# A change to a kernel

A Trainium2 kernel in Tile for eight cores. Each change is traced through the code before it is run; then its result is given, and at the end why.

## The inputs

From the reference program:

~~~python
kernel_name = 'mk_cond_seq_d2_seqx_r4_d69f15'
~~~

The reference program's inputs, by name, type and shape, before any split over the cores:

~~~text
x: bfloat16 [16, 256, 256]
cond_1024: bfloat16 [16, 256]
condB_cfgscale: bfloat16 [16]
L0_cond_norm_in_w: bfloat16 [256]
L0_cond_pre_w: bfloat16 [256, 256]
L0_cond_harm_w: bfloat16 [256, 16]
L0_cond_harm_b: bfloat16 [256]
L0_cond_style_w: bfloat16 [256, 256]
L0_cond_merge_w: bfloat16 [256, 512]
L0_cond_merge_b: bfloat16 [256]
L0_cond_ffn_w1: bfloat16 [1024, 256]
L0_cond_ffn_b1: bfloat16 [1024]
L0_cond_ffn_w2: bfloat16 [256, 1024]
L0_cond_ffn_b2: bfloat16 [256]
L0_cond_norm_out_w: bfloat16 [256]
L1_cond_W_ada: bfloat16 [256, 256]
L1_cond_b_ada: bfloat16 [256]
L1_cond_ln1_g: bfloat16 [256]
L1_cond_ln1_b: bfloat16 [256]
L1_cond_Wqkv: bfloat16 [3072, 256]
L1_cond_qn_g: bfloat16 [64]
L1_cond_qn_b: bfloat16 [64]
L1_cond_kn_g: bfloat16 [64]
L1_cond_kn_b: bfloat16 [64]
L1_cond_Wout: bfloat16 [256, 1024]
L1_cond_mlp_g: bfloat16 [256]
L1_cond_mlp_b: bfloat16 [256]
L1_cond_Wgate: bfloat16 [8, 256]
L1_cond_fc1s: bfloat16 [8, 1024, 256]
L1_cond_b1s: bfloat16 [8, 1024]
L1_cond_fc2s: bfloat16 [8, 256, 1024]
L1_cond_b2s: bfloat16 [8, 256]
~~~

## The kernel

This version passes the check below. Parts that the changes do not touch are left out, as marked.

~~~python
import numpy as np
import ml_dtypes
import concourse.bass as bass
from concourse import mybir
from concourse.libnrt import ArmIdentity, get_fabric
F32 = mybir.dt.float32
F16 = mybir.dt.float16
BF = mybir.dt.bfloat16
AF = mybir.ActivationFunctionType
OP = mybir.AluOpType
AX = mybir.AxisListType
ENG = mybir.EngineType
GROUPS = [list(range(8))]
CORES = ("core_a", "core_b", "hbm")
NPASS = 6
CAP = 96
NPC = 4
LAG = 8
RATE = 1
ND = 1
PACE = (1, 1, 1, 2, 2, 3)
def input_shard_spec():
    return {
        "x": (CORES, None, None),
        "cond_1024": (CORES, None),
        "condB_cfgscale": (CORES,),
        "L1_cond_fc1s": (CORES, None, None),
        "L1_cond_fc2s": (CORES, None, None),
        "L0_cond_ffn_w1": (CORES, None),
        "L0_cond_ffn_w2": (None, CORES),
        "L1_cond_Wout": (None, CORES),
    }
def _bf(a):
    return np.ascontiguousarray(a).astype(ml_dtypes.bfloat16)
def _consts():
    p = np.arange(128)
    ident = np.eye(128, dtype=np.float32)
    cent = np.eye(128, dtype=np.float32) - (p[:, None] // 64 == p[None, :] // 64) / 64.0
    T = 256
# ... lines 40 to 68 left out
    maskr = ((p % 16)[:, None] == np.arange(16)[None, :]).astype(np.float16)
    return _bf(cb1), _bf(cb2), _bf(selT.reshape(16, -1)), np.ascontiguousarray(cf), np.ascontiguousarray(maskr)
def kernel(tc, ins, outs):
    nc = tc.nc
    out = outs[0]
    PE, ACT, DVE, POOL, SP = nc.tensor, nc.scalar, nc.vector, nc.gpsimd, nc.sync
# ... lines 75 to 80 left out
    with tc.sbuf_pool(name="keep", bufs=1) as kp:
        def K(shape, dt, name):
            return kp.tile(shape, dt, name=name)
        CB1 = K([128, cb1_np.shape[1]], BF, "CB1")
        CB2 = K([128, cb2_np.shape[1]], BF, "CB2")
        CF = K([128, cf_np.shape[1]], F32, "CF")
        MR = K([128, 16], F16, "MR")
        b2all = K([8, 256], BF, "b2all")
        EXPO = K([128, 3], F32, "EXPO")
        E6, E5, ONE = EXPO[:, 0:1], EXPO[:, 1:2], EXPO[:, 2:3]
        VB = K([128, 24], F32, "VB")
        B1S = K([128, 64], F32, "B1S")
        tok = K([128, 4, 264], F32, "tok")
        gme = K([128, 8, 4], F32, "gme")
        gmx = K([128, 8, 4], F32, "gmx")
        gm = gme[:].rearrange("p e n -> p n e")
        WALL = K([128, 8, 4096], BF, "WALL")
        tokn = K([128, 4, 256], BF, "tokn")
        IDB, ONES, HST = CB1[:, 0:128], CB1[:, 640:768], CB1[0:16, 768:1024]
        FOLD = CB1[:, 128:640].rearrange("p (k t) -> p k t", k=2)
        CENT, TRI = CB2[:, 0:128], CB2[:, 128:256]
        SEL = CB2[:, 256:416]
        IOTAB = CB2[:, 416 : 416 + CAP]
        IDF, THR0, CPS, STEP = CF[:, 0:128], CF[:, 128:129], CF[:, 129 : 129 + NPASS], CF[:, 129 + NPASS : 129 + 2 * NPASS]
        SLOT = CF[0:CAP, 129 + 2 * NPASS : 130 + 2 * NPASS]
        B1, B2, BADA, LG, LB, MG, MLB = VB[:, 0:8], VB[:, 8:10], VB[:, 10:12], VB[:, 12:14], VB[:, 14:16], VB[:, 16:18], VB[:, 18:20]
        QB = VB[:, 20:21]
        fpool = tc.sbuf_pool(name="fr", bufs=1)
        fp = fpool.__enter__()
        fwork = tc.sbuf_pool(name="fw", bufs=2)
        wk = [fwork.__enter__()]
        front = tc.psum_pool(name="ps", bufs=1)
        ps = front.__enter__()
        share = {
            "aTa": "a", "q0": "a", "aTb": "b", "q1": "b", "LA": "c", "k0": "c", "LB": "d", "k1": "d",
# ... lines 116 to 118 left out
        def T(shape, dt, name):
            return fp.tile(shape, dt, name=name, tag=share.get(name, name))
        def W(shape, dt, tag, bufs=None):
            return wk[0].tile(shape, dt, name=tag, tag=tag, bufs=bufs)
        def A(shape=(128, 512), dt=F32):
            return ps.tile(list(shape), dt, name="A", tag="A", bufs=6)
# ... lines 125 to 135 left out
        SELT = SELTt[:].rearrange("p (t m) -> p t m", t=16)
        xt = T([128, 4, 256], BF, "xt")
        def vec(eng, tile_, row, key, n):
            eng.dma_start(out=tile_[row : row + n, :], in_=ins[key][:].rearrange("(c p) -> c p", p=128))
        def row(eng, dst, key):
            eng.dma_start(out=dst, in_=ins[key][:].rearrange("(o d) -> o d", o=1))
        def load_w(eng, name, key, ot, inn, pat="(t p) i -> p t i"):
            t = T([128, ot, inn], BF, name)
            eng.dma_start(out=t[:], in_=ins[key].rearrange(pat, p=128))
            return t
        TABLE = "natural_log_exp_and_others"
        ACT.preload_act_table_set(TABLE)
# ... lines 148 to 150 left out
        for _ in range(6):
            PE.matmul(pe_up[:], lhsT=sE[:, 0:128], rhs=sE[:], start=True, stop=True)
        for t_ in wrow + [b2row, SELTt]:
            DVE.memset(t_[:], 0.0)
# ... lines 155 to 200 left out
        def evac(dst, src, eng=None, scale=None, bias=None):
# ... lines 202 to 204 left out
            if eng == "v":
# ... lines 206 to 209 left out
                elif scale is None:
                    DVE.tensor_scalar(dst, src, bias, None, OP.add)
                else:
                    DVE.tensor_scalar(dst, src, scale, bias, OP.mult, OP.add)
            else:
                if scale is None and bias is None:
                    ACT.copy(dst, src)
                else:
                    ACT.activation(dst, src, AF.Identity, bias=0.0 if bias is None else bias, scale=1.0 if scale is None else scale)
        def transpose_rows(dst, src, ot, kc, scale=None, rhs=None, t0=0, eng=None):
            step = 8 if rhs is None else 4
            for c in range(kc):
                for g in range(0, ot, step):
                    n = min(step, ot - g)
                    pt = A([128, n, 128], BF if rhs is None else F32)
                    for i in range(n):
                        blk = src[:, t0 + g + i, c * 128 : (c + 1) * 128]
                        if rhs is None:
                            PE.transpose(pt[:, i, :], blk, IDB)
                        else:
                            PE.matmul(pt[:, i, :], lhsT=blk, rhs=rhs, start=True, stop=True)
                    evac(dst[:, c, g * 128 : (g + n) * 128], pt[:].rearrange("p n o -> p (n o)"), eng, scale=None if scale is None else scale(c))
                    yield
        def transpose_cols(dst, src, kc):
            for g in range(0, kc, 4):
                n = min(4, kc - g)
                pt = A([128, n, 256], BF)
                for i in range(n):
                    for o in range(2):
                        PE.transpose(pt[:, i, o * 128 : (o + 1) * 128], src[:, o, (g + i) * 128 : (g + i + 1) * 128], IDB)
                evac(dst[:, g : g + n, 0:256], pt[:])
                yield
        def rsqrt(dst, src, eps_, op=OP.add, tmp=None):
            tmp = dst if tmp is None else tmp
            if op == OP.max:
                DVE.tensor_scalar(tmp, src, eps_, None, op)
                ACT.activation(tmp, tmp, AF.Ln)
            else:
                ACT.activation(tmp, src, AF.Ln, bias=(E6 if eps_ == 1e-6 else E5)[0 : tmp.shape[0], :])
            ACT.activation(dst, tmp, AF.Exp, scale=-0.5)
        DVE.memset(EXPO[:, 0:1], 1e-6)
        DVE.memset(EXPO[:, 1:2], 1e-5)
        DVE.memset(EXPO[:, 2:3], 1.0)
        XR = T([128, 2, 264], BF, "XR")
        WGT = XR[:, :, 256:264]
        DVE.memset(XR[:], 0.0)
        VA = T([128, 10], F32, "VA")
        COND, NIW, HB, NOW = VA[:, 0:4], VA[:, 4:6], VA[:, 6:8], VA[:, 8:10]
# ... lines 258 to 263 left out
        SH1 = T([128, 8, 520], BF, "SH1")
        SH2 = T([128, 8, 1032], BF, "SH2")
        condT = T([128, 2, 2], BF, "condT")
        tgb = T([128, 2, 2], BF, "tgb")
# ... lines 268 to 271 left out
        FS = T([128, 4096], BF, "FS")
        def prep_gate():
            ph = A([16, 256], BF)
            for o in range(2):
                PE.transpose(ph[:, o * 128 : (o + 1) * 128], harm[:, o, :], IDB)
            hwT = T([16, 256], BF, "hwT")
            DVE.tensor_copy(hwT[:], ph[:])
# ... lines 279 to 282 left out
            for c in range(2):
                PE.matmul(pg[:, c, :], lhsT=hwT[:, c * 128 : (c + 1) * 128], rhs=HST, start=True, stop=True)
            yield from transpose_rows(preT, pre_n, 2, 2, scale=lambda c: NIW[:, c : c + 1], eng="v")
            for c in range(2):
# ... lines 287 to 292 left out
        def prep_dir():
            yield from transpose_rows(styT, sty_n, 2, 2, eng="v")
            ptg = A([128, 2, 2], F32)
            for m in range(2):
                for c in range(2):
                    PE.matmul(ptg[:, m, :], lhsT=styT[:, c, m * 128 : (m + 1) * 128], rhs=condT[:, c, :], start=(c == 0), stop=(c == 1))
            DVE.tensor_copy(tgb[:], ptg[:])
            ACT.activation(tsqb[:], ptg[:], AF.Square)
            ACT.activation(sg[:], condT[:], AF.Exp, scale=-1.0)
            prep_xr()
            yield
        def prep_target():
            pts = A([128, 2], F32)
            for c in range(2):
                PE.matmul(pts[:], lhsT=ONES, rhs=tsqb[:, c, :], start=(c == 0), stop=(c == 1))
            rsqrt(rnt[:], pts[:], 1e-24, OP.max, rnt[:])
            DVE.tensor_scalar(cfgh[:], cfgb[:], 2.0, -2.0, OP.min, OP.max)
            DVE.tensor_scalar(cfgh[:], cfgh[:], 0.5, None, OP.mult)
            DVE.tensor_scalar(omc[:], cfgh[:], -1.0, 1.0, OP.mult, OP.add)
            DVE.scalar_tensor_tensor(rnt[:], rnt[:], -1.0, cfgh[:], OP.mult, OP.mult)
            yield
        def prep_row():
            for b in range(2):
                pr = A([1, 256], F32)
                for c in range(2):
                    PE.matmul(pr[:], lhsT=tgb[:, c, b : b + 1], rhs=mrgT[:, 2 + c, :], start=(c == 0), stop=(c == 1))
                ACT.copy(wrow[b][0:1, :], pr[:])
            yield
        def prep_xr():
            pw = A([128, 2, 8], BF)
            for c in range(2):
                PE.transpose(pw[:, c, :], wg_n[:, c * 128 : (c + 1) * 128], IDB[0:8, 0:8])
            for c in range(2):
                DVE.tensor_copy(XR[:, c, c * 128 : (c + 1) * 128], IDB)
            DVE.tensor_copy(XR[:, :, 256:264], pw[:])
        def prep_share():
            p1 = A([128, 4, 128], BF)
            for c in range(2):
                PE.transpose(p1[:, c, :], w1p[:, c * 128 : (c + 1) * 128], IDB)
            for o in range(2):
                PE.transpose(p1[:, 2 + o, :], w2p[:, o, :], IDB)
            for c in range(2):
                ACT.activation(OWN1[:, c * 128 : (c + 1) * 128], p1[:, c, :], AF.Copy, scale=NOW[:, c : c + 1])
            ACT.copy(OWN1[:, 256:512], p1[:, 2:4, :].rearrange("p n o -> p (n o)"))
            pg = A([128, 8], F32)
            for c in range(2):
# ... lines 339 to 341 left out
        def prep_share2():
            pq = A([128, 4, 128], F32)
            for i in range(2):
                for c in range(2):
                    PE.matmul(pq[:, 2 * i + c, :], lhsT=qkvp[:, i, c * 128 : (c + 1) * 128], rhs=CENT, start=True, stop=True)
            evac(OWN2[:, 0:512], pq[:].rearrange("p n o -> p (n o)"), "s")
            p2 = A([128, 4, 128], BF)
            for c in range(2):
                PE.transpose(p2[:, c, :], qkvp[:, 2, c * 128 : (c + 1) * 128], IDB)
            for o in range(2):
                PE.transpose(p2[:, 2 + o, :], wop[:, o, :], IDB)
            ACT.copy(OWN2[:, 512:1024], p2[:].rearrange("p n o -> p (n o)"))
            po = A([128, 8], F32)
            for c in range(2):
                PE.matmul(po[:], lhsT=wop[:, c, :], rhs=WGT[:, c, :], start=(c == 0), stop=(c == 1))
            DVE.tensor_copy(OWN2[:, 1024:1032], po[:])
            with tc.collective(replica_groups=GROUPS, shared_outs=[SH1[:], SH2[:]], sems=2) as cc:
                i0 = cc.remote_dma_broadcast_einops(SH1[:], OWN1[:], remote_sem=cc.sems[0], repeat="R p f -> S p R f")
                i1 = cc.remote_dma_broadcast_einops(SH2[:], OWN2[:], remote_sem=cc.sems[1], repeat="R p f -> S p R f")
                cc.wait_inc(cc.sems[0], i0, acquire=[SH1[:]])
                cc.wait_inc(cc.sems[1], i1, acquire=[SH2[:]])
            yield
        def prep_ffn():
            pvb = A([128, 22], BF)
            PE.transpose(pvb[:], vpb[:], IDB[0:22, 0:22])
            DVE.tensor_copy(VB[:, 0:22], pvb[:])
            b2c = T([128, 2], BF, "b2c")
            DVE.tensor_copy(b2c[:], B2)
            pb2 = A([1, 8], F32)
            for c in range(2):
                PE.matmul(pb2[:], lhsT=b2c[:, c : c + 1], rhs=WGT[:, c, :], start=(c == 0), stop=(c == 1))
            DVE.tensor_copy(b2row[0:1, 256:264], pb2[:])
            yield
        def prep_shift():
            DVE.tensor_scalar(sg[:], sg[:], 1.0, None, OP.add)
            DVE.reciprocal(sg[:], sg[:])
            sil = T([128, 2, 2], BF, "sil")
# ... lines 379 to 385 left out
            lbb = T([128, 2], F32, "lbb")
            DVE.tensor_tensor(lbb[:], LB, BADA, OP.add)
            for m in range(2):
                DVE.tensor_scalar(sh[:, m, :], psh[:, m, :], lbb[:, m : m + 1], None, OP.add)
            yield
        def prep_gains():
            v_ = SELTt[0:16, 0:1024].rearrange("p (a d) -> p a d", d=64)
            for i in range(2):
                DVE.tensor_tensor(v_, v_, gains[:, i : i + 1, :].broadcast_to([16, 16, 64]), OP.mult)
            DVE.tensor_scalar(VB[:, 22:23], QB, VB[:, 21:22], 0.125, OP.mult, OP.mult)
            yield
        def prep_out():
            pvc = A([128, 64], BF)
            PE.transpose(pvc[:], vpc[:], IDB[0:64, 0:64])
            DVE.tensor_copy(B1S[:], pvc[:])
            yield
        def prep_fs(q):
            pt = A([128, 8, 128], BF)
            for i in range(8):
                if q < 2:
                    PE.transpose(pt[:, i, :], f1_n[:, i, q * 128 : (q + 1) * 128], IDB)
                else:
                    PE.transpose(pt[:, i, :], f2_n[:, i % 2, ((q - 2) * 4 + i // 2) * 128 : ((q - 2) * 4 + i // 2 + 1) * 128], IDB)
            yield
            DVE.tensor_copy(FS[:, q * 1024 : (q + 1) * 1024], pt[:].rearrange("p n o -> p (n o)"))
            yield
        def prep_expert():
            with tc.collective(replica_groups=GROUPS, shared_outs=[WALL[:]], sems=1) as cc:
                i0 = cc.remote_dma_broadcast_einops(WALL[:], FS[:], remote_sem=cc.sems[0], repeat="R p f -> S p R f")
                cc.wait_inc(cc.sems[0], i0, acquire=[WALL[:]])
        def background():
            pv = A([128, 10], BF)
            PE.transpose(pv[:], vpa[:], IDB[0:10, 0:10])
            DVE.tensor_copy(VA[:], pv[:])
            DVE.tensor_copy(condT[:].rearrange("p c b -> p b c"), COND.rearrange("p (b c) -> p b c", b=2))
# ... lines 421 to 450 left out
        def fill(n):
            for _ in range(n):
                done.add(next(bg, "end"))
        def need(name):
            while name not in done:
                fill(1)
        QA, QBB, QC, QD = (T([128, 2, 2, 512], BF, n) for n in ("LA", "LB", "LC", "LD"))
# ... lines 458 to 461 left out
        HB_ = (slice(0, 256), slice(256, 512))
        def lead():
# ... lines 464 to 474 left out
            for c in range(2):
                for j in range(4):
                    PE.transpose(px[:, c, j * 128 : (j + 1) * 128], xt[:, j, c * 128 : (c + 1) * 128], IDB)
            evac(xT[:], px[:], "v")
            for b in range(2):
# ... lines 480 to 483 left out
                evac(fT[:, :, HB_[b]], pf[:], "v" if b else "s")
                if not b:
                    fill(1)
            need("gate")
# ... lines 488 to 504 left out
            sc = W([128, 512], F32, "sc", 1)
            oms = W([128, 512], BF, "oms", 1)
            for b in range(2):
                DVE.tensor_scalar(rg[:, HB_[b]], pqs[:, HB_[b]], 1e-24, None, OP.max)
# ... lines 509 to 515 left out
            for b in range(2):
                h = HB_[b]
                DVE.scalar_tensor_tensor(sc[:, h], pd[:, h], rnt[:, b : b + 1], rg[:, h], OP.mult, OP.mult)
                DVE.tensor_scalar(oms[:, h], sc[:, h], omc[:, b : b + 1], None, OP.add)
                DVE.tensor_tensor(u[:, :, h], gT[:, :, h], oms[:, h].rearrange("p (o t) -> p o t", o=1).broadcast_to([128, 2, 256]), OP.mult)
            need("target")
            for b in range(2):
                DVE.tensor_scalar(sE[0:1, HB_[b]], sc[0:1, HB_[b]], -1.0, cfgh[0:1, b : b + 1], OP.mult, OP.add)
            for m in range(2):
                for c in range(2):
# ... lines 526 to 532 left out
            for m in range(2):
                PE.matmul(pr[:], lhsT=ONES, rhs=ysq[:, m, :], start=(m == 0), stop=(m == 1))
            ry = W([128, 512], BF, "oms", 1)
            ryf = W([128, 512], F32, "rg", 1)
            for b in range(2):
# ... lines 538 to 556 left out
        ZR = T([128, 2, 8, 2, 2, 1], F32, "ZR")
        redo = {}
        late = []
        def chain(b):
            x1, st, mv = (T([128, 2, w], F32, f"{n}{b}") for n, w in (("x1", 264), ("st", 6), ("mv", 2)))
            r1 = T([128, 2], F32, f"r1{b}")
            hn = T([128, 2, 256], BF, f"hn{b}")
            for n in range(2):
                pn = A([128, 264], F32)
                tt = slice(b * 256 + n * 128, b * 256 + (n + 1) * 128)
                PE.matmul(pn[:], lhsT=ONES, rhs=b2row[:], start=True, stop=False)
                for c in range(2):
                    PE.matmul(pn[:], lhsT=xT[:, c, tt], rhs=XR[:, c, :], start=False, stop=False)
# ... lines 570 to 574 left out
                DVE.bn_aggr(mv[:, n, :], st[:, n, :])
                evac(x1[:, n, :], pn[:], "s")
            rsqrt(r1[:], mv[:, :, 1], 1e-5)
            for n in range(2):
                DVE.tensor_scalar(hn[:, n, :], x1[:, n, 0:256], mv[:, n, 0:1], r1[:, n : n + 1], OP.subtract, OP.mult)
            yield 1
            hT = T([128, 2, 256], BF, f"hT{b}")
            phn = A([128, 2, 256], BF)
            for c in range(2):
                for n in range(2):
                    PE.transpose(phn[:, c, n * 128 : (n + 1) * 128], hn[:, n, c * 128 : (c + 1) * 128], IDB)
            for c in range(2):
                evac(hT[:, c, :], phn[:, c, :], "v", scale=LG[:, c : c + 1], bias=sh[:, c, b : b + 1])
            yield 1
            qh = T([128, 8, 256], BF, f"q{b}")
            kh = T([128, 8, 256], BF, f"k{b}")
            def qk(tp):
                return (qh if tp < 4 else kh)[:, 2 * (tp % 4) : 2 * (tp % 4) + 2, :]
            pvar = [None, None]
            sqs = []
            rB = [T([128, 256], BF, f"rB{i}{b}") for i in range(2)]
            def variance(tp):
                j = tp // 4
                if tp % 4 == 0:
                    pvar[j] = ps.tile([128, 256], F32, name="V", tag="V", bufs=2)
                for i in range(2):
                    t = 2 * (tp % 4) + i
                    PE.matmul(pvar[j][:], lhsT=SEL[:, 30 - 2 * t : 158 - 2 * t], rhs=sqs[tp][:, i, :], start=(t == 0), stop=(t == 7))
                if tp % 4 == 3:
                    rBf = W([128, 256], F32, "rBf", 1)
                    rsqrt(rB[j][:], pvar[j][:], 1e-5, tmp=rBf[:])
            def scale_pair(tp):
                pb = A([128, 2, 256])
                for i in range(2):
                    PE.matmul(pb[:, i, :], lhsT=SELT[:, 2 * tp + i, :], rhs=rB[tp // 4][:], start=True, stop=True)
                v_ = qk(tp)
                DVE.tensor_tensor(v_, pb[:], v_, OP.mult)
                if tp < 4:
                    DVE.tensor_scalar(v_, v_, VB[:, 22:23], None, OP.add)
            for tp in range(8):
                wo_ = 0 if tp < 4 else 256
                pq = A([128, 2, 256])
                for i in range(2):
                    m = (tp % 4) * 2 + i
                    for c in range(2):
                        PE.matmul(pq[:, i, :], lhsT=SH2[:, m, wo_ + c * 128 : wo_ + (c + 1) * 128], rhs=hT[:, c, :], start=(c == 0), stop=(c == 1))
                evac(qk(tp), pq[:], "s")
                sq = W([128, 2, 256], BF, "sq", 4)
# ... lines 623 to 631 left out
            variance(6)
            vS = T([128, 2, 16, 66], BF, f"vS{b}")
            POOL.memset(vS[:, :, :, 64:66], 1.0)
            for n in range(2):
                for hf in range(2):
                    pvv = A([128, 8, 64], F32)
                    for c in range(2):
                        PE.matmul(pvv[:].rearrange("p (r h) d -> p r (h d)", r=4), lhsT=hT[:, c, n * 128 : (n + 1) * 128], rhs=SH2[:, 4 * hf : 4 * hf + 4, 512 + c * 128 : 640 + c * 128], start=(c == 0), stop=(c == 1))
                    evac(vS[:, n, hf * 8 : (hf + 1) * 8, 0:64], pvv[:])
                    if not n:
                        if not hf:
                            variance(7)
                        else:
                            scale_pair(1)
                    else:
                        if not hf:
                            scale_pair(4)
                        else:
                            scale_pair(5)
                    yield 1
            oS = T([128, 2, 1024], BF, f"oS{b}")
            Ps = {}
            oT = T([128, 8, 256], BF, f"oT{b}")
            pw_ = []
            def flip_oT(t0):
                pt = A([128, 2, 256], BF)
                for t in range(2):
                    for n in range(2):
                        PE.transpose(pt[:, t, n * 128 : (n + 1) * 128], oS[:, n, (t0 + t) * 128 : (t0 + t + 1) * 128], IDB)
                evac(oT[:, t0 : t0 + 2, :], pt[:], "v" if t0 % 4 else "s")
            def project(t0):
                for n in range(2):
                    if t0 == 0:
                        pw_.append(A([128, 264], F32) if b else ps.tile([128, 264], F32, name="V", tag="V", bufs=2))
                    for t in range(t0, t0 + 2):
                        PE.matmul(pw_[n][:], lhsT=oT[:, t, n * 128 : (n + 1) * 128], rhs=SH2[:, t, 768:1032], start=(t == 0), stop=(t == 7))
            def attend(t):
                s = [A([128, 2, 256]) for _ in range(2)]
                for mt in range(2):
                    for hh in range(2):
                        PE.matmul(
                            s[hh][:, mt, :],
                            lhsT=kh[hh * 64 : hh * 64 + 64, t, mt * 128 : (mt + 1) * 128],
                            rhs=qh[hh * 64 : hh * 64 + 64, t, :],
                            start=True, stop=True,
                        )
                P = W([128, 2, 2, 256], BF, "P", 5)
                for hh in range(2):
                    ACT.activation(P[:, hh], s[hh][:], AF.Exp)
                Ps[t] = P
            def weigh(t):
                P = Ps[t]
                po = A([128, 2, 2, 66], F32)
                for nt in range(2):
                    for hh in range(2):
                        for mt in range(2):
                            PE.matmul(
                                po[:, nt, hh, :],
                                lhsT=P[:, hh, mt, nt * 128 : (nt + 1) * 128],
                                rhs=vS[:, mt, 2 * t + hh, :],
                                start=(mt == 0), stop=(mt == 1),
                            )
                rz = ZR[:, b, t]
                DVE.reciprocal(rz, po[:, :, :, 64:65])
                for nt in range(2):
                    DVE.tensor_tensor(
                        oS[:, nt, t * 128 : (t + 1) * 128].rearrange("p (h d) -> p h d", h=2),
                        po[:, nt, :, 0:64], rz[:, nt].broadcast_to([128, 2, 64]), OP.mult)
            for t in range(8):
                attend(t)
                if t < 2:
                    scale_pair(t + 2)
                    scale_pair(t + 6)
                yield 1
                if t:
                    weigh(t - 1)
                    yield 1
            for t0 in (0, 2, 4):
                flip_oT(t0)
            weigh(7)
            if b:
                zin = W([128, 64], F32, "sc", 1)
                zc = T([128, 1], BF, "zc")
                zv = ZR[:].rearrange("p b t n h o -> p (b t n h o)")
                DVE.tensor_scalar(zin[:], zv, 1e-20, None, OP.is_ge)
                DVE.scalar_tensor_tensor(zin[:], zv, 1e20, zin[:], OP.is_le, OP.mult, accum_out=zc[:])
            yield 1
            def residual():
                for n in range(2):
                    DVE.tensor_tensor(tok[:, 2 * b + n, 256:264], pw_[n][:, 256:264], x1[:, n, 256:264], OP.add)
                if b:
                    late[:] = [(pw_[n], x1) for n in range(2)]
                    return
                for n in range(2):
                    DVE.tensor_tensor(tok[:, n, 0:256], pw_[n][:, 0:256], x1[:, n, 0:256], OP.add)
                token_stats(0)
                token_stats(1)
            project(0)
            project(2)
            flip_oT(6)
            if b:
                pzc = A([1, 1])
                PE.matmul(pzc[:], lhsT=zc[:], rhs=ONES[:, 0:1], start=True, stop=True)
                DVE.tensor_copy(zint[:], pzc[:])
            project(4)
            project(6)
            residual()
            def exact():
                for h in range(16):
                    t, r = h // 2, slice(h % 2 * 64, h % 2 * 64 + 64)
                    for n in range(2):
                        s = A([128, 256])
                        PE.matmul(s[:], lhsT=qh[r, t, n * 128 : (n + 1) * 128], rhs=kh[r, t, :], start=True, stop=True)
                        m = W([128, 1], F32, "xm")
                        DVE.tensor_reduce(m[:], s[:], AX.X, OP.max)
                        DVE.tensor_scalar(m[:], m[:], -1.0, None, OP.mult)
                        P = W([128, 256], BF, "jk")
                        ACT.activation(P[:], s[:], AF.Exp, bias=m[:])
                        pt = A([128, 2, 128], BF)
                        for i in range(2):
                            PE.transpose(pt[:, i, :], P[:, i * 128 : (i + 1) * 128], IDB)
                        PT = W([128, 2, 128], BF, "oms", 1)
                        ACT.copy(PT[:], pt[:])
                        po = A([128, 66])
                        for i in range(2):
                            PE.matmul(po[:], lhsT=PT[:, i, :], rhs=vS[:, i, h, :], start=(i == 0), stop=(i == 1))
                        rz = W([128, 1], F32, "xz")
                        DVE.reciprocal(rz[:], po[:, 64:65])
                        DVE.tensor_scalar(oS[:, n, h * 64 : h * 64 + 64], po[:, 0:64], rz[:], None, OP.mult)
                for t0 in (0, 2, 4, 6):
                    flip_oT(t0)
                pw_.clear()
                for t0 in (0, 2, 4, 6):
                    project(t0)
                residual()
            redo[b] = exact
            yield 1
        def gating():
            def rest(n):
                DVE.tensor_tensor(tok[:, 2 + n, 0:256], late[n][0][:, 0:256], late[n][1][:, n, 0:256], OP.add)
            L = tok[:, :, 256:264]
            token_scale(0)
            token_norm(0, POOL, 0, 1)
            mx = W([128, 4, 1], F32, "mx", 1)
            DVE.tensor_reduce(mx[:], L, AX.X, OP.max)
            ge = W([128, 4, 8], F32, "ge", 1)
            DVE.tensor_tensor(ge[:], L, mx[:].broadcast_to([128, 4, 8]), OP.subtract)
            ACT.activation(ge[:], ge[:], AF.Exp)
            gs = W([128, 4, 1], F32, "gs", 1)
            rest(0)
            DVE.tensor_reduce(gs[:], ge[:], AX.X, OP.add)
            DVE.reciprocal(gs[:], gs[:])
            DVE.tensor_tensor(gm, ge[:], gs[:].broadcast_to([128, 4, 8]), OP.mult)
            POOL.tensor_copy(gmx[:], gme[:])
            rest(1)
            token_stats(2)
            token_stats(3)
            token_norm(0, DVE, 1, 2)
        zint = K([1, 1], mybir.dt.int32, "zint")
        tst = K([128, 4, 6], F32, "tst")
        tmv = K([128, 4, 2], F32, "tmv")
        trs = K([128, 4], F32, "trs")
        def token_stats(n):
            DVE.bn_stats(tst[:, n, :], tok[:, n, 0:256])
            DVE.bn_aggr(tmv[:, n, :], tst[:, n, :])
        def token_scale(b):
            tb = slice(2 * b, 2 * b + 2)
            rsqrt(trs[:, tb], tmv[:, tb, 1], 1e-5)
        def token_norm(b, eng=DVE, lo=0, hi=2):
            for n in range(2 * b + lo, 2 * b + hi):
                eng.tensor_scalar(tokn[:, n, :], tok[:, n, 0:256], tmv[:, n, 0:1], trs[:, n : n + 1], OP.subtract, OP.mult)
        order = tc.manual_schedule(engines={ENG.PE, ENG.Activation, ENG.DVE})
        order.__enter__()
        lead()
        c0, c1 = chain(0), chain(1)
        ahead = behind = 0
        live0 = live1 = True
        next(c0)
        next(c1)
        next(c0)
        next(c1)
        while live0 or live1:
            if live0:
                u = next(c0, "end")
                live0 = u != "end"
                ahead += u == 1
                fill(RATE)
            if (ahead >= LAG or not live0) and live1:
                live1 = next(c1, "end") != "end"
                ahead -= 1
                behind += 1
                fill(RATE)
        need("expert")
        order.__exit__(None, None, None)
        good = nc.values_load(zint[:], min_val=0, max_val=8192)
        with tc.If(good > 8191, preferred_fallthrough_block=True) as cmp:
            with tc.manual_schedule(engines={ENG.PE, ENG.Activation, ENG.DVE}):
                gating()
        with cmp.Else():
            for b in range(2):
                redo[b]()
            gating()
        order = tc.manual_schedule(engines={ENG.PE, ENG.Activation, ENG.DVE})
        order.__enter__()
        token_scale(1)
        front.__exit__(None, None, None)
        fwork.__exit__(None, None, None)
        fpool.__exit__(None, None, None)
        with (
            tc.sbuf_pool(name="bk", bufs=1, reuse_waits="tile") as bp,
            tc.sbuf_pool(name="bw", bufs=2, reuse_waits="tile") as bw,
            tc.psum_pool(name="pt", bufs=1, reuse_waits="tile") as pq2,
        ):
            wk[0] = bw
            def Q(shape, dt=F32):
                return pq2.tile(list(shape), dt, name="Q", tag="Q", bufs=3)
            def T(shape, dt, name):
                return bp.tile(shape, dt, name=name)
            VT = T([128, 8, 4], F32, "VT")
            VR = T([128, 4, 8, 16], F32, "VR")
            THR = T([128, 8], F32, "THR")
            every = T([128, 8, 4, 256], BF, "every")
            wal = [WALL[:, e] for e in range(8)]
            with tc.collective(replica_groups=GROUPS, shared_outs=[VT[:], THR[:], every[:]], sems=2 + NPC) as cc:
                i0 = cc.remote_dma_broadcast_einops(VT[:], gmx[:], remote_sem=cc.sems[0], rearrange="R P S F -> S P R F")
                def bank(i, shape=(128, 2, 256)):
                    return pq2.tile(list(shape), F32, name=f"acc{i}", tag=f"acc{i}", bufs=1)
                y0 = bank(0)
                V16 = bank(1, (128, 512))
                tokT = T([128, 2, 512], BF, "tokT")
                yd = [[(y0, 0), (y0, 1)]]
                def H():
                    return pq2.tile([128, 512], F32, name="H", tag="H", bufs=3)
                def token_flip(b):
                    pt = Q([128, 2, 256], BF)
                    for c in range(2):
                        for n in range(2):
                            PE.transpose(pt[:, c, n * 128 : (n + 1) * 128], tokn[:, 2 * b + n, c * 128 : (c + 1) * 128], IDB)
                    for c in range(2):
                        evac(tokT[:, c, HB_[b]], pt[:, c, :], "s", scale=MG[:, c : c + 1], bias=MLB[:, c : c + 1])
                def hidden(e, g, b, m0, nm):
                    ph_ = H()
                    for i in range(nm):
                        for c in range(2):
                            PE.matmul(ph_[:, i * 256 : (i + 1) * 256], lhsT=wal[e][:, c * 1024 + (m0 + i) * 128 : c * 1024 + (m0 + i + 1) * 128], rhs=tokT[:, c, HB_[b]], start=(c == 0), stop=(c == 1))
                    for i in range(nm):
                        ACT.activation(g[:, m0 + i, HB_[b]], ph_[:, i * 256 : (i + 1) * 256], AF.Gelu_apprx_tanh, bias=B1S[:, e * 8 + m0 + i : e * 8 + m0 + i + 1])
                def outer(e, g, n, k):
                    t_, i_ = yd[e][n]
                    PE.matmul(t_[:, i_, :], lhsT=g[:, k, n * 128 : (n + 1) * 128], rhs=wal[e][:, 2048 + k * 256 : 2048 + (k + 1) * 256], start=(k == 0), stop=(k == 7))
                def dense():
                    g = T([128, 8, 512], BF, "gd")
                    for m in range(0, 8, 2):
                        hidden(0, g, 0, m, 2)
                        yield
                    for m in range(0, 8, 2):
                        hidden(0, g, 1, m, 2)
                        yield
                        for k in range(4):
                            outer(0, g, m // 4, (m % 4) * 2 + k)
                        yield
                    y1 = pq2.tile([128, 2, 256], F32, name="H", tag="H", bufs=3)
                    yd[0] += [(y1, 0), (y1, 1)]
                    for n in (2, 3):
                        for k in range(8):
                            outer(0, g, n, k)
                            if k % 4 == 3:
                                yield
                dn = dense()
                def pace(n):
                    for _ in range(n):
                        next(dn, None)
# ... lines 904 to 916 left out
                for k in range(NPASS):
# ... lines 918 to 921 left out
                    pc = Q([128, 16])
                    PE.matmul(pc[:], lhsT=cnt[:].broadcast_to([128, 128]), rhs=MR[:], start=True, stop=True)
                    jn = W([128, 16], F32, "jn")
                    DVE.scalar_tensor_tensor(base[:, k + 1 : k + 2], base[:, k : k + 1], part[:, k : k + 1], CPS[:, k : k + 1], OP.add, OP.add)
                    DVE.scalar_tensor_tensor(jn[:], pc[:], 512.0, STEP[:, k : k + 1].broadcast_to([128, 16]), OP.is_ge, OP.mult, accum_out=part[:, k + 1 : k + 2])
                DVE.tensor_tensor(thr[:], base[:, NPASS : NPASS + 1], part[:, NPASS : NPASS + 1], OP.add)
                i1 = cc.remote_dma_broadcast_einops(THR[:], thr[:], remote_sem=cc.sems[1], repeat="R p f -> S p (R f)")
                cc.wait_inc(cc.sems[1], i1, acquire=[THR[:]])
# ... lines 930 to 935 left out
                ppos = Q([128, 4, 8])
                PE.matmul(ppos[:], lhsT=TRI, rhs=mskb[:], start=True, stop=False)
                for n in range(1, 4):
                    PE.matmul(ppos[:, n:4], lhsT=ONES, rhs=mskb[:, 0 : 4 - n], start=False, stop=(n == 3))
# ... lines 940 to 947 left out
                def stage_s(e, pos=pos):
                    S = W([128, 4, CAP], BF, "S1", 4)
                    DVE.tensor_tensor(S[:], IOTAB.rearrange("p (o s) -> p o s", o=1).broadcast_to([128, 4, CAP]), pos[:, :, e : e + 1].broadcast_to([128, 4, CAP]), OP.is_equal)
                    Ss[e] = S
                def stage_t(e):
                    ST = W([CAP, 512], BF, "ST", 4)
                    DVE.tensor_scalar(ST[:], posB[:, e], SLOT, None, OP.is_equal)
                    STs[e] = ST
                def stage_a(e, pos=pos, flip=False):
                    if e not in Ss:
                        stage_s(e, pos)
                    S = Ss[e]
# ... lines 960 to 964 left out
                    for c in range(2):
                        DVE.tensor_scalar(xs[:, c, :], px_[:, c, :], MG[:, c : c + 1], MLB[:, c : c + 1], OP.mult, OP.add)
                    xsT[e] = xs
                    if not flip:
                        return
                    pst = Q([CAP, 4, 128], BF)
                    for n in range(4):
                        PE.transpose(pst[:, n, :], S[:, n, :], IDB)
                    ST = W([CAP, 512], BF, "ST", 4)
                    ACT.copy(ST[:], pst[:].rearrange("p n t -> p (n t)"))
                    STs[e] = ST
                def stage_b(e):
                    g = W([128, 8, CAP], BF, "hg", 2)
                    for hf in range(2):
                        ph_ = pq2.tile([128, 4, CAP], F32, name="H", tag="H", bufs=3)
                        for i in range(4):
                            m = hf * 4 + i
                            for c in range(2):
                                PE.matmul(ph_[:, i, :], lhsT=wal[e][:, c * 1024 + m * 128 : c * 1024 + (m + 1) * 128], rhs=xsT[e][:, c, :], start=(c == 0), stop=(c == 1))
                        hb = W([128, 4, CAP], F32, "hb", 2)
                        DVE.tensor_tensor(hb[:], ph_[:], B1S[:, e * 8 + hf * 4 : e * 8 + hf * 4 + 4].rearrange("p (m o) -> p m o", o=1).broadcast_to([128, 4, CAP]), OP.add)
                        ACT.activation(g[:, hf * 4 : hf * 4 + 4, :], hb[:], AF.Gelu_apprx_tanh)
                    hg[e] = g
                def stage_c(e):
                    py_ = Q([CAP, 257])
                    for k in range(8):
                        PE.matmul(py_[:, 0:256], lhsT=hg[e][:, k, :], rhs=wal[e][:, 2048 + k * 256 : 2048 + (k + 1) * 256], start=(k == 0), stop=(k == 7))
                    for n in range(4):
                        PE.matmul(py_[:, 256:257], lhsT=Ss[e][:, n, :], rhs=gmb[:, n, e : e + 1], start=(n == 0), stop=(n == 3))
                    wsl = W([CAP, 1], F32, "wsl", 2)
                    DVE.tensor_copy(wsl[:], py_[:, 256:257])
                    Y = W([CAP, 256], BF, "Y", 2)
                    evac(Y[:], py_[:, 0:256], "v" if e % 2 else "s", scale=wsl[:])
                    return Y
                def stage_d(e, Y, window=0):
                    if window:
                        for i in range(2):
                            pm = Q([128, 2, 256])
                            for n in range(2):
                                PE.matmul(pm[:, n, :], lhsT=STs[e][:, (2 * i + n) * 128 : (2 * i + n + 1) * 128], rhs=Y[:], start=True, stop=True)
                            DVE.tensor_tensor(tok[:, 2 * i : 2 * i + 2, 0:256], tok[:, 2 * i : 2 * i + 2, 0:256], pm[:], OP.add)
                        return
                    for n in range(4):
                        PE.matmul(acc[n // 2][:, n % 2, :], lhsT=STs[e][:, n * 128 : (n + 1) * 128], rhs=Y[:], start=False, stop=(e == 7 and n % 2 == 1))
                def every_token(lo, hi):
                    for e in range(ND):
                        for n in range(lo, hi):
                            t_, i_ = yd[e][n]
                            yb = W([128, 256], BF, "yb", 4)
                            ACT.activation(yb[:], t_[:, i_, :], AF.Identity, scale=gmm[:, n, e : e + 1])
                            POOL.tensor_tensor(tok[:, n, 0:256], tok[:, n, 0:256], yb[:], OP.add)
                ppT = Q([8, 4, 128], BF)
                for n in range(4):
                    PE.transpose(ppT[:, n, :], pos[:, n, :], IDB)
                posT = T([8, 4, 128], BF, "posT")
                ACT.copy(posT[:], ppT[:])
                posB = T([CAP, 8, 512], BF, "posB")
                posD = tc.dram_tile([8, 512], BF, name="posD")
# ... lines 1023 to 1030 left out
                for n in range(4):
                    PE.transpose(pgm[:, n, :], gmb[:, n, :], IDB)
                gmT = T([8, 4, 128], BF, "gmT")
                ACT.copy(gmT[:], pgm[:])
                every_token(0, 2)
                pace(1)
# ... lines 1037 to 1040 left out
                Y = None
                for e in range(ND, 8):
# ... lines 1043 to 1049 left out
                    if e == 6:
                        crowd = nc.values_load(zint[:], min_val=0, max_val=512)
                    if e + 2 < 8:
                        stage_a(e + 2)
# ... lines 1054 to 1061 left out
                    if e == ND + 1:
# ... lines 1063 to 1068 left out
                        DVE.tensor_reduce(most[:], ptot[:, ND:8], AX.X, OP.max)
                        DVE.tensor_copy(zint[:], most[0:1, :])
                order.__exit__(None, None, None)
                def window(w):
                    posw = W([128, 4, 8], BF, "posw")
                    DVE.tensor_scalar(posw[:], posf[:], -1.0 * CAP * w, None, OP.add)
                    for e in range(ND, 8):
                        stage_s(e, posw)
                        stage_a(e, flip=True)
                        stage_b(e)
                        stage_d(e, stage_c(e), w)
                FO = T([128, 4, 256], BF, "FO")
                def total():
                    for n in range(4):
                        DVE.tensor_tensor(FO[:, n, :], acc[n // 2][:, n % 2, :], tok[:, n, 0:256], OP.add)
                with tc.If(crowd > CAP, preferred_fallthrough_block=False) as cmp:
                    window(1)
                    with tc.If(crowd > 2 * CAP):
                        for w in range(2, 6):
                            window(w)
                    total()
                with cmp.Else():
                    total()
                per = 4 // NPC
# ... lines 1093 to 1119 left out
~~~

## The check

Each version is built for the chip and then run in the instruction-level simulator with its race detector on. The run must end, and the outputs must be finite and agree with the reference within bounds. A version can fail by a data race, a semaphore race, a deadlock, NaN or inf, wrong values, a read of memory that it has not written, or a refusal by the build. The simulator fills memory that was never written with NaN and refuses most reads of bytes that still belong to an earlier tile. Tile gives a tile its slot at its first write; tiles of one tag take their slots in the order in which the code first writes them, while other ready work may be reordered; a deadlock over slots is found when the kernel is built.

## Change 1, to the kernel above

~~~diff
--- before.py
+++ after.py
@@ -736,12 +736,17 @@
             project(4)
             project(6)
             residual()
-            def exact():
-                for h in range(16):
-                    t, r = h // 2, slice(h % 2 * 64, h % 2 * 64 + 64)
+            vH = vS[:].rearrange("p i (t h) d -> p i t h d", h=2)
+            def exact(t):
+                kx = W([128, 256], BF, "xk", 1)
+                qx = W([128, 256], BF, "xq", 1)
+                DVE.tensor_copy(kx[:], kh[:, t, :])
+                DVE.tensor_copy(qx[:], qh[:, t, :])
+                for h in range(2):
+                    r = slice(h * 64, h * 64 + 64)
                     for n in range(2):
                         s = A([128, 256])
-                        PE.matmul(s[:], lhsT=qh[r, t, n * 128 : (n + 1) * 128], rhs=kh[r, t, :], start=True, stop=True)
+                        PE.matmul(s[:], lhsT=qx[r, n * 128 : (n + 1) * 128], rhs=kx[r, :], start=True, stop=True)
                         m = W([128, 1], F32, "xm")
                         DVE.tensor_reduce(m[:], s[:], AX.X, OP.max)
                         DVE.tensor_scalar(m[:], m[:], -1.0, None, OP.mult)
@@ -754,20 +759,31 @@
                         ACT.copy(PT[:], pt[:])
                         po = A([128, 66])
                         for i in range(2):
-                            PE.matmul(po[:], lhsT=PT[:, i, :], rhs=vS[:, i, h, :], start=(i == 0), stop=(i == 1))
+                            PE.matmul(po[:], lhsT=PT[:, i, :], rhs=vH[:, i, t, h, :], start=(i == 0), stop=(i == 1))
                         rz = W([128, 1], F32, "xz")
                         DVE.reciprocal(rz[:], po[:, 64:65])
-                        DVE.tensor_scalar(oS[:, n, h * 64 : h * 64 + 64], po[:, 0:64], rz[:], None, OP.mult)
-                for t0 in (0, 2, 4, 6):
-                    flip_oT(t0)
-                pw_.clear()
-                for t0 in (0, 2, 4, 6):
-                    project(t0)
-                residual()
-            redo[b] = exact
+                        DVE.tensor_scalar(oX[:, n, h * 64 : h * 64 + 64], po[:, 0:64], rz[:], None, OP.mult)
+                pt = A([128, 2, 128], BF)
+                for n in range(2):
+                    PE.transpose(pt[:, n, :], oX[:, n, :], IDB)
+                PT = W([128, 2, 128], BF, "oms", 1)
+                ACT.copy(PT[:], pt[:])
+                for n in range(2):
+                    pw = A([128, 264], F32)
+                    PE.matmul(pw[:], lhsT=PT[:, n, :], rhs=SH2[:, t, 768:1032], start=True, stop=True)
+                    DVE.tensor_tensor(x1[:, n, :], x1[:, n, :], pw[:], OP.add)
+            oX = T([128, 2, 128], BF, f"oX{b}")
+            def settle():
+                DVE.tensor_copy(tok[:, 2 * b : 2 * b + 2, :], x1[:])
+                if not b:
+                    token_stats(0)
+                    token_stats(1)
+            redo[b] = exact, settle
             yield 1
         def gating():
             def rest(n):
+                if not late:
+                    return
                 DVE.tensor_tensor(tok[:, 2 + n, 0:256], late[n][0][:, 0:256], late[n][1][:, n, 0:256], OP.add)
             L = tok[:, :, 256:264]
             token_scale(0)
@@ -823,13 +839,17 @@
                 fill(RATE)
         need("expert")
         order.__exit__(None, None, None)
-        good = nc.values_load(zint[:], min_val=0, max_val=8192)
-        with tc.If(good > 8191, preferred_fallthrough_block=True) as cmp:
+        good = nc.values_load(zint[:], min_val=0, max_val=9999)
+        with tc.If(good > 9000, preferred_fallthrough_block=True) as cmp:
             with tc.manual_schedule(engines={ENG.PE, ENG.Activation, ENG.DVE}):
                 gating()
         with cmp.Else():
+            with tc.For_i(0, 8, 1) as t:
+                for b in range(2):
+                    redo[b][0](t)
+            late.clear()
             for b in range(2):
-                redo[b]()
+                redo[b][1]()
             gating()
         order = tc.manual_schedule(engines={ENG.PE, ENG.Activation, ENG.DVE})
         order.__enter__()
~~~

### Trace

1. The diff in its order.
   - `vH = vS[:].rearrange("p i (t h) d -> p i t h d", h=2)`: a view of vS [128,2,16,66], with no bytes moved.
   - `exact()` becomes `exact(t)`. It has new work tags `xk` and `xq` (bufs=1, [128,256] BF) and copies kh[:, t, :] and qh[:, t, :] into them. The head loop now runs over 2 heads instead of 16.
   - The value matmul reads `vH[:, i, t, h, :]`; results go to `oX` instead of oS.
   - `flip_oT`, `pw_.clear()`, `project` and `residual()` leave the fallback. In their place come a transpose of oX into an A tile, a PT copy (tag `oms`), two [128,264] A tiles `pw`, and an in-place add into x1.
   - `oX` is a new T tile, [128,2,128] BF, one per b. `settle()` copies x1 into tok and, for b=0, redoes the stats.
   - `rest(n)` returns at once when `late` is empty.
   - `max_val` 8192 becomes 9999; the threshold 8191 becomes 9000.
   - The Else block holds `For_i(0, 8, 1)`, then `late.clear()`, the two settles and gating.

2. Which branch runs? ZR is [128,2,8,2,2,1], so 64 reciprocals per partition. `zc` counts per partition those within 1e-20 to 1e20, at most 64. `pzc` sums over 128 partitions, so `zint` is at most 128*64 = 8192. `good > 9000` is therefore false on every input, and Else always runs, on all eight cores alike. The value lies within 0..9999, so the load's bound is kept. The fallback is now the path under test.

3. Is the head arithmetic the same? Old head h=5 gives t=2, r=64:128 and v index 5. New t=2, h=1 gives r=64:128, and vH[:, i, 2, 1] is vS index 2*2+1=5. For t=0, h=0 it is index 0; for t=7, h=1 index 15. The lhsT slice `qx[r, n*128:(n+1)*128]` is 64 partitions by 128 queries, and rhs `kx[r, :]` is 64 by 256 keys, both starting at the same partition (0 or 64). s is [128,256], as A((128,256)) allocates. The bias shift, Exp, P transpose, PT copy and 66-column product keep their shapes, and column 64 is the ones column from `POOL.memset(vS[:, :, :, 64:66], 1.0)`. Per-head values agree.

4. Is oX full before its transpose? For each n in 0..1 and h in 0..1, `oX[:, n, h*64 : h*64+64]` writes columns 0:64 and 64:128, so all 256 elements per partition are written in every trip before `PE.transpose(pt[:, n, :], oX[:, n, :], IDB)`. The name is bound after `def exact`, but the call comes only after the chain has run past `oX = T(...)`, since `redo[b]` is set after it. T in `chain` still means the front pool then, as its redefinition comes inside the later `with`. The first write lies inside the loop, and each trip writes before it reads, so no value has to survive a trip.

5. Does the sum equal the old projection? Old: `pw_[n]` accumulates oT[:, t]ᵀ @ SH2[:, t, 768:1032] over t=0..7, then adds x1. New: in trip t, PT[:, n, :] is oX[:, n]ᵀ, [128 features, 128 tokens], and the product with SH2[:, t, 768:1032] is [128,264], a single start/stop matmul. `DVE.tensor_tensor(x1[:, n, :], x1[:, n, :], pw[:], OP.add)` adds it in fp32. After t=7, x1 holds x1 plus the full sum, gate logits in columns 256:264 included.
   Had x1 already been altered? The printed `residual()` only reads x1 and writes tok, so x1 enters the loop as `evac(x1[:, n, :], pn[:], "s")` left it. A double count does not occur.

6. Does tok come out whole? `settle` writes tok[:, 2b:2b+2, :] (2 by 264) from x1 (2 by 264), overwriting what the fast path left. For b=0 token_stats(0) and (1) refresh tmv, which token_scale(0) in gating reads. For b=1 gating itself calls token_stats(2) and (3).
   Would `rest` spoil rows 2 and 3 by writing pw_+x1 again? `late.clear()` runs while Else is traced, before its gating, so `rest` is empty there. The If branch was traced earlier, with two entries in `late`. The Python order holds for both.

7. Operands addressed by a loop register. t indexes kh and qh as DVE copy inputs, vH and SH2 as moving operands on PE. Each t step stays inside the partition's row: kh by 256, vH by 132, SH2 by 1032 elements, so dim 0 still alone gives the partitions, as the Trainium skill's SBUF page demands. The greatest offset, t=7, is in range: SH2 has 8 rows and vH t runs 0..7. Stationary operands come from qx, PT, oX and P at fixed addresses. The x1 add has one PSUM input and one SBUF input; the skill's PSUM page allows one tensor from PSUM on VectorE.

8. PSUM slots. A has 6 bufs, V has 2: 8 banks, plus none new. Could the b=1 pw_ tiles, two A slots last read in the If branch, starve the loop? Even if both counted as held, 4 are left. A head-row needs s, pt and po, each consumed before the next must exist; the tail needs pt and pw one at a time. No A tile of the loop waits on a later one of the same loop. Sizes: s 1024 B, pw 1056 B, pt 512 B, all within 2 KiB. Bank conflicts between engines are ordered by Tile's tracker.

9. Work slots of one buffer. `oms`: the inner PT is written by ACT.copy, read by two po matmuls, then the next PT is written; the outer PT follows the fourth. In the b=1 half, kx and qx reuse xk and xq after b=0's last s matmul. Each wait points to earlier code, so no circle over slots arises. The two halves merely serialise.

10. Order across trips. x1 is read and written in trip t and again in t+1. The default back edge is drain, barrier, semaphore reset, barrier, so trip t+1 sees trip t's x1, and the bufs=1 tags are free. After the loop, settle reads x1 on DVE behind the same barrier. The loop's resets touch Tile's own semaphores; the collectives use `cc.sems`, and the WALL collective's wait is issued under `need("expert")` before the branch.

11. Are sources still alive? qh, kh, vS and SH2 were read by the old exact too, and x1 by its residual, so the tile lifetimes reach the Else block in either version. New SBUF is 512 B for each oX and each of xk and xq, 2 KiB per partition in all; the front pool's total cannot be formed, with declarations left out, and the share table is partly unseen too (oX0 and oX1 are new names).

12. Weighing. The threshold forces the fallback, but the fallback computes the same softmax, projection, residual, gating and stats; it is not a stub. The riskiest access is the loop-carried x1 update, closed by the `For_i` back-edge barrier and the single fp32 add per (t, n). What remains open is the builder's handling of a dynamic loop inside Else with a tile first written there, and the 2 KiB of space; nothing printed turns either into a fault. The forecast is that the version ends with right values.

Verdict before the run: it passes the check (chance of passing: 75 in 100).

### Result

The version deadlocked.

~~~text
concourse.bass_interp.DeadlockException: Deadlock detected!
Tile A_1447 (needed by I-1431, BassTileLoopBlock from kernel.py::847) is waiting for a slot of tag 'A' (without tag= or offset=, a tile's tag is its name) of pool 'ps' (bufs=6); only 2 of that tag's slots are held (by A_1362, A_1365), but this control-flow block can't start until as many are free as its body uses.
If the tiles on a line above must be live at the same time, raise bufs= for their tag or give some of them another tag.
Core 0 deadlocked waiting for tile slot A_1447 (space=PSUM, bytes=262144, tag=Some("A_ps_117")) in instruction I-1431
Core 0, ins I-1617, InstTensorCopy from kernel.py::777 deadlocked waiting for instruction I-1529, InstTensorTensor from kernel.py::774 to complete in instruction I-1617
Core 0, ins I-1617, InstTensorCopy from kernel.py::777 deadlocked waiting for instruction I-1526, InstTensorTensor from kernel.py::774 to complete in instruction I-1617
Core 0, ins I-1618, InstBNStats from kernel.py::811 deadlocked waiting for instruction I-1617, InstTensorCopy from kernel.py::777 to complete in instruction I-1618
Core 0, ins I-1619, InstBNStatsAggregate from kernel.py::812 deadlocked waiting for instruction I-1618, InstBNStats from kernel.py::811 to complete in instruction I-1619
Core 0, ins I-1620, InstBNStats from kernel.py::811 deadlocked waiting for instruction I-1617, InstTensorCopy from kernel.py::777 to complete in instruction I-1620
Core 0, ins I-1621, InstBNStatsAggregate from kernel.py::812 deadlocked waiting for instruction I-1620, InstBNStats from kernel.py::811 to complete in instruction I-1621
Core 0, ins I-1623, InstActivation from kernel.py::248 deadlocked waiting for instruction I-1621, InstBNStatsAggregate from kernel.py::812
~~~

## Trying a fix

The block from kernel.py::847, the new For_i, waits for A_1447 although only A_1362 and A_1365 hold slots of tag A. By the message, it cannot start until as many are free as its body uses, so the four left are too few. The holders are evidently chain 1's two pw_ tiles: project(0) makes them with A if b, with two matmuls between them, and late keeps them for rest in the If arm, so they stay live across the conditional. I-1617, settle's copy, merely waits for the x1 adds, I-1526 and I-1529; the last line is cut. The new For_i sets this off; straight-line exact could proceed with four. A repair must leave all six A slots free there. Tag V has two slots that the body never uses, and chain 0's pw_ already leaves them in residual.

~~~diff
--- before.py
+++ after.py
@@ -663,5 +663,5 @@
                 for n in range(2):
                     if t0 == 0:
-                        pw_.append(A([128, 264], F32) if b else ps.tile([128, 264], F32, name="V", tag="V", bufs=2))
+                        pw_.append(ps.tile([128, 264], F32, name="V", tag="V", bufs=2))
                     for t in range(t0, t0 + 2):
                         PE.matmul(pw_[n][:], lhsT=oT[:, t, n * 128 : (n + 1) * 128], rhs=SH2[:, t, 768:1032], start=(t == 0), stop=(t == 7))
~~~

Both late tiles now hold V slots, so all six A slots can be free when the loop starts. Chain 0's projections and residual come earlier in code without a yield between them, and chain 1's variance tiles have been read by then, so V should not form a circle. PSUM stays at eight banks. What remains is a hidden fault in the register-indexed loop, in the first writes of oX inside it, or in left-out uses of V. Chance of passing: 77 in 100.

The patched version passed the check.

The pass confirms that the loop block can be placed once both `pw_` pairs use tag `V`, and that the forced fallback gives right values; the patched version was not run on a chip. The patch cures the fault and keeps the whole change. It gives up the separate slots of chain 1's `pw_`, which now wait for chain 0's last reads. "A repair must leave all six A slots free there" is too strong: loop tiles on another free tag would also do.

## Why change 1 failed

The rule that decides the case is that Tile places a dynamic loop as one block, which starts only when as many slots of a tag are free as its body uses for tiles first written in it. It comes from the message's own clause about a control-flow block. One trip allocates 15 `A` tiles per `b`: 12 for `s`, `pt` and `po`, then one `pt` and two `pw`. That is 30 in all over 6 slots, so the body can claim more than the 4 left.

The holders cannot give way first, because `late[:] = [(pw_[n], x1) for n in range(2)]` hands them to `rest`, whose reads stand in the If arm.

Before the change the same two tiles were held, but the unrolled `exact` took its slots one by one and could turn over the other 4.

On a chip. The build stops while the instructions are being ordered, so no program exists and nothing reaches a chip.

The trace in hindsight. Step 8 went wrong. It found the two tiles and then closed with "Even if both counted as held, 4 are left", on the ground that "No A tile of the loop waits on a later one of the same loop". It assumed without checking that a loop block takes slots one at a time, like the unrolled code it replaced.

The printed code gave the warning: `bufs=6`, far more than 6 `A` allocations per trip, and two `A` tiles kept alive by `late`. `late.clear()`, which step 6 traced correctly as Python, empties a list and releases no slot, as the If arm's reads had already been recorded.

Step 12 left open the builder's handling of the loop, but named the first write of `oX` and the SBUF space instead of the slots of `A`. The patched version passed with both of those unchanged. Steps 2 and 3 hold: the Else arm is forced, and it yields right values. Step 10 was loose on a point that did not decide the case: the `cc.wait_inc` on WALL only announces a count and waits for nothing where it stands.

To carry over. When straight-line code becomes a dynamic Tile loop, compare the slots its body uses of each tag for tiles first written in it with `bufs` minus the tiles still live across the loop, including those whose last reader stands in the other arm of an If.
